# A change to a kernel

A Trainium2 kernel in raw Bass. Each change is traced through the code before it is run; then its result is given, and at the end why.

## The inputs

From the reference program:

~~~python
kernel_name = 'mk_adaln_ffn_d1_seqx_r4_ede8f9'
_drawn_inputs = setup_inputs
def setup_inputs(seed: int=0):
    np.random.seed(seed)
    _w = jnp.asarray
    def _rec_inputs():
        import jax
        import jax.numpy as jnp
        _rk = jax.random.key(seed)
        x = -0.000125 + 0.9999 * jax.random.normal(jax.random.fold_in(_rk, 1), (32, 256, 256), jnp.float32)
        _lenS = 256 - jax.random.randint(jax.random.fold_in(_rk, 7), (32,), 0, max(1, 256 // 4) + 1, jnp.int32)
        _lenS2 = 256 - jax.random.randint(jax.random.fold_in(_rk, 8), (32,), 0, max(1, 256 // 4) + 1, jnp.int32)
        cond_1024 = 0.00513981 + 1.0024 * jax.random.normal(jax.random.fold_in(_rk, 11), (32, 256), jnp.float32)
        return (x, cond_1024)
    x, cond_1024 = _rec_inputs()
    def _L0_cond_setup():
        import jax, jax.numpy as jnp
        import numpy as np
        IN_FEATURES = 256
        OUT_FEATURES = 256
        BATCH = 32
        SEQ = 256
        EPS = 1e-08
        key = jax.random.key(seed)
        k1, k2, k3 = jax.random.split(key, 3)
        Efou = jax.random.normal(k1, (BATCH, SEQ, IN_FEATURES), dtype=jnp.float32)
        y = jax.random.normal(k2, (BATCH, IN_FEATURES), dtype=jnp.float32)
        weight = jax.random.normal(k3, (IN_FEATURES, OUT_FEATURES), dtype=jnp.float32)
        return {'Efou': Efou, 'y': y, 'weight': weight}
    _L0_cond_all = _L0_cond_setup()
    _L0_cond_in = {k: v for k, v in _L0_cond_all.items() if k in ('weight',)}
    del _L0_cond_all
    def _L0_ffn_setup():
        import jax, jax.numpy as jnp
        import numpy as np
        B, S, D = (4, 512, 256)
        EXP = 4
        H = EXP * D
        E = 8
        TOP_K = 2
        key = jax.random.key(seed)
        ks = jax.random.split(key, 8)
        scale1 = 1.0 / np.sqrt(D)
        scale2 = 1.0 / np.sqrt(H)
        x = jax.random.normal(ks[0], (B, S, D), dtype=jnp.float32)
        W1 = jax.random.uniform(ks[1], (E, D, H), jnp.float32, -scale1, scale1)
        b1 = jax.random.uniform(ks[2], (E, H), jnp.float32, -scale1, scale1)
        W2 = jax.random.uniform(ks[3], (E, H, D), jnp.float32, -scale2, scale2)
        b2 = jax.random.uniform(ks[4], (E, D), jnp.float32, -scale2, scale2)
        Wr = jax.random.uniform(ks[5], (D, E), jnp.float32, -scale1, scale1)
        br = jax.random.uniform(ks[6], (E,), jnp.float32, -scale1, scale1)
        return {'input_emb': x, 'W1': W1, 'b1': b1, 'W2': W2, 'b2': b2, 'Wr': Wr, 'br': br}
    _L0_ffn_all = _L0_ffn_setup()
    _L0_ffn_in = {k: v for k, v in _L0_ffn_all.items() if k in ('W1', 'b1', 'W2', 'b2', 'Wr', 'br')}
    del _L0_ffn_all
    return {'x': x, 'cond_1024': cond_1024, 'L0_cond_weight': _L0_cond_in['weight'], 'L0_ffn_W1': _L0_ffn_in['W1'], 'L0_ffn_b1': _L0_ffn_in['b1'], 'L0_ffn_W2': _L0_ffn_in['W2'], 'L0_ffn_b2': _L0_ffn_in['b2'], 'L0_ffn_Wr': _L0_ffn_in['Wr'], 'L0_ffn_br': _L0_ffn_in['br']}
def setup_inputs(seed=0):
    import zlib
    import numpy as np
    out = dict(_drawn_inputs(seed))
    spreads = {}
    factors = {'L0_ffn_b1': 5.447, 'L0_ffn_b2': 4.419}
    for name, (base, spread) in spreads.items():
        noise = np.random.default_rng([zlib.crc32(name.encode()), seed]).standard_normal(out[name].shape)
        drawn = base * np.exp(spread * noise) if base else spread * noise
        out[name] = jnp.asarray(drawn.astype(out[name].dtype))
    for name, factor in factors.items():
        out[name] = (out[name] * factor).astype(out[name].dtype)
    return out
~~~

## The kernel

This version passes the check below. Parts that the changes do not touch are left out, as marked.

~~~python
import concourse.bass as bass
from concourse import mybir
from contextlib import ExitStack
def bass_adaln_moe_ffn(
    nc: bass.Bass,
    x: bass.AP,
    xT: bass.AP,
    condT: bass.AP,
    w: bass.AP,
    wT: bass.AP,
    wr: bass.AP,
    br: bass.AP,
# ... lines 13 to 17 left out
):
# ... lines 19 to 24 left out
    AX = mybir.AxisListType
    ds = bass.ds
    P = 128
    T, D = x.shape
    DC = D // P
    B = condT.shape[2]
    S = T // B
    ST = S // P
    NT = T // P
    E = br.shape[0]
    HC = b1.shape[2]
    NQ = experts.shape[1]
    CQ = HC // NQ
    QW = experts.shape[3]
    W1Q = DC * CQ * P
    TOPK = 2
    Q = (out.shape[0] - T) // P
    TB = Q * P
    UNITS = TOPK * T // P
    QB = 2
    TBT = QB * P
    NA = -(-(UNITS - 2 * E) // Q)
# ... lines 47 to 49 left out
    MOVED = (Q - QB) * NA
    N_SPARE = -(-(NSC + Q) // Q)
    NHALF = -(-LEFT // QB)
    NJ = -(-T // TB)
# ... lines 54 to 57 left out
    NHP = 3
# ... lines 59 to 62 left out
    NS = 4
    NX = 4
    NZ = 3
# ... lines 66 to 68 left out
    GT = U * ST
    NG = NT // GT
    HT = NT // 2
# ... lines 72 to 76 left out
    NTG = NT // TG
    HG = NTG // 2
    BG = 512 // P
    NSEG = 3 * E
    NJ1 = T // 2 // TB
    N1 = -(-(TOPK * T // 2 - E * (TB - 1)) // TB)
    NSC1 = N1 * Q
    NB_MIN = NA + -(-(UNITS - Q * NA) // QB)
    ACT_HI = (3, 6, 7)
    TAIL_HI = (0, 3, 6, 7)
    HPT = 3
    LATE_ACT = (8, 9, 12)
# ... lines 89 to 99 stand in the diff
    ctx = ExitStack()
    with ctx:
        def sb(name, shape, dt, stack=ctx):
            return stack.enter_context(nc.sbuf_tensor(name, shape, dt))
        def sem(name):
            return ctx.enter_context(nc.semaphore(name))
# ... lines 106 to 118 left out
        ident_r = sb("ident_r", [P, P], f32r)
# ... lines 120 to 157 left out
        before = sb("before", [P, P], bf16)
        ones_bf = sb("ones_bf", [P, P], bf16)
        ident_bf = sb("ident_bf", [P, P], bf16)
        ones = sb("ones", [P, NSEG], f32)
        carry = sb("carry", [P, E, HT], f32)
        incl = [sb(f"incl{r}", [P, E, HT], f32) for r in range(2)]
# ... lines 164 to 171 left out
        more = sb("more", [P, E, NJ], f32)
        count_e = sb("count_e", [P, E], f32)
        nb_e = sb("nb_e", [P, E], f32)
        full_e = sb("full_e", [P, E], f32)
        full_q = sb("full_q", [P, E], f32)
        ends = sb("ends", [P, NSEG], f32)
        full_from = sb("full_from", [P, E], f32)
# ... lines 179 to 189 left out
        steps = sb("steps", [P, NJ], f32)
        blocks = sb("blocks", [P, MAXB + 1], f32)
        ended = sb("ended", [P, MAXB + 1], f32)
        row_no = sb("row_no", [P, 1], f32)
# ... lines 194 to 236 left out
        hot = sb("hot", [P, TOPK, HT, 2, E, 2], bf16, stage_b)
# ... lines 238 to 248 left out
        psum = ctx.enter_context(nc.psum_tensor("psum", [P, 8, 512], f32))
        bank = [psum[:, i, :] for i in range(8)]
        d_ps, dr_ps = bank[0], bank[1]
        m_ps = [bank[2 + c] for c in range(DC)]
        m_late_ps = [bank[3][:, 0:HB * E], bank[2][:, 0:HB * E]]
        z_ps = [psum[:, (4 + ST * u) % 8:(4 + ST * u) % 8 + ST, 0:ZW] for u in range(NZ)]
        def z_at(b):
            return z_ps[b % NZ if b < HB else (b + 1) % 2]
        side = bank[2]
        rank_ps = side[:, 0:E * HT].rearrange("p (e n) -> p e n", e=E)
        total_ps = side[:, E * HT:2 * E * HT].rearrange("p (e n) -> p e n", e=E)
        col_ps, table_ps = side[:, 0:NTG], side[:, NTG:NTG + NSC]
        pick_ps = bank[3].rearrange("p (k n e) -> p k n e", k=4, e=E)
        prefer_ps, bias_ps, tie_ps, rest_ps = [pick_ps[:, k] for k in range(4)]
        rank_sum_ps = bank[3][:, 0:HT * E].rearrange("p (n e) -> p n e", e=E)
# ... lines 264 to 269 stand in the diff
            into = [bank[0], bank[1], side, side][g // BG]
            return into[:, (g % BG) * P:(g % BG + 1) * P]
        def parts_before(g):
            if g == HG - 1:
                return HG
            return min((g // BG + 1) * BG, HG - 1) if g < HG else (g // BG + 1) * BG
        h_ps = [bank[i] for i in range(HPT)]
        y_ps = [bank[NHP + q] for q in range(Q)]
        zt_ps = [bank[NHP + Q + c] for c in range(DC)]
# ... lines 279 to 301 left out
        s_zps = sem("s_zps")
# ... lines 303 to 316 left out
        s_block = sem("s_block")
# ... lines 318 to 321 left out
        s_hot = sem("s_hot")
        s_hot2 = sem("s_hot2")
# ... lines 324 to 329 left out
        s_part = sem("s_part")
        s_psb = sem("s_psb")
        s_tab = sem("s_tab")
        s_dec = sem("s_dec")
        s_early = sem("s_early")
        s_blocks = sem("s_blocks")
        s_idx_early = sem("s_idx_early")
        s_idx = sem("s_idx")
        s_raw = [sem(f"s_raw{k}") for k in range(NQ)]
        s_whi = sem("s_whi")
        s_wlo = sem("s_wlo")
# ... lines 341 to 346 stand in the diff
        s_zhi = sem("s_zhi")
        s_zlo = sem("s_zlo")
        s_rnext = sem("s_rnext")
        s_rcur = sem("s_rcur")
# ... lines 351 to 367 left out
        def tiles_of(b, tail):
            return QB * b + MOVED if tail else Q * b
        def by_tile(a):
            return a.rearrange("p e n -> p n e")
        def last_of(eng):
            eng.wait_ge(s_blocks, N_BLOCKS)
            return eng.value_load(n_blocks[0:1, 1:2], min_val=NB_MIN - 1 - NA, max_val=MAXB - 1 - NA) + NA
        def row_hot_at(g):
            if g < HG:
                return early_row_hot[g][:]
            return row_hot[(LATE_DVE + LATE_ACT).index(g)][:]
        def is_early(b):
            return isinstance(b, int) and b < N1
        def row_of(b):
            return z_row[b % 2] if is_early(b) else z_row[0]
        def y_at(b):
# ... lines 384 to 392 stand in the diff
            return isinstance(b, int) and b < N1 - 1 and c in ACT_HI
        def hhi_act(b, c, tail):
            if tail:
                return b * len(TAIL_HI) + (N1 - 1) * len(ACT_HI) - NA * len(TAIL_HI) + TAIL_HI.index(c) + 1
            return b * len(ACT_HI) + ACT_HI.index(c) + 1
        def expert_of(eng, b):
            if is_early(b):
                eng.wait_ge(s_early, N_EARLY)
                return eng.value_load(early_expert[0:1, b:b + 1], min_val=0, max_val=E - 1)
            if isinstance(b, int):
                eng.wait_ge(s_blocks, N_BLOCKS)
            return eng.value_load(block_expert[0:1, ds(b, 1)], min_val=0, max_val=E - 1)
        def segment_of(eng, b):
            if is_early(b):
                return eng.value_load(early_expert[0:1, b:b + 1], min_val=0, max_val=E - 1)
            return eng.value_load(block_segment[0:1, ds(b, 1)], min_val=0, max_val=NSEG - 1)
        block = ctx.enter_context(nc.Block())
        @block.sync
        def _(sp):
# ... lines 412 to 428 left out
            sp.dma_start(br_rep[:], br.rearrange("(a e) -> a e", a=1).to_broadcast([P, E])).then_inc(s_bias, 16)
# ... lines 430 to 433 left out
            def load_d(i):
# ... lines 435 to 438 left out
                sp.dma_start(d_rep[:, u // U, u % U:u % U + end - first].rearrange("p b z -> p (b z)"),
                             d_rows[first:end, :].rearrange("(a b) z -> a (b z)", a=1)
                             .to_broadcast([P, (end - first) * ZW])).then_inc(s_drep[i], 16)
# ... lines 442 to 460 left out
            sp.dma_start(b2_all[:].rearrange("p e d -> p (e d)"),
                         b2.rearrange("(a e) d -> a (e d)", a=1).to_broadcast([P, E * D])).then_inc(s_expert_bias, 16)
            sp.wait_ge(s_wf, HB * N_FOLD)
            load_weights(0, 1)
            sp.wait_ge(s_xs, B * DC)
# ... lines 466 to 483 left out
        def _(pool):
# ... lines 485 to 488 left out
            pool.memset(ones[:], 1.0).then_inc(s_const, 1)
# ... lines 490 to 502 left out
            pool.iota(steps[:], pattern=[[TB, NJ]], base=0, channel_multiplier=0, **exact).then_inc(s_const, 1)
# ... lines 504 to 506 left out
            pool.iota(row_no[:], pattern=[[0, 1]], base=1, channel_multiplier=1, **exact).then_inc(s_const, 1)
# ... lines 508 to 510 left out
            pool.tensor_copy(ident_r[:], ident[:]).then_inc(s_const, 1)
# ... lines 512 to 514 left out
            def x_lo_of(b):
                pool.wait_ge(s_xhi, b + 1)
                pool.tensor_tensor(out=x_lo[b % NX][:], in0=x_s[b % NS][:], in1=x_hi[b % NX][:].bitcast(f32),
                                   op=ALU.subtract).then_inc(s_xlo, 1)
            def router_columns(b):
                if b >= 2:
                    pool.wait_ge(s_zps, b - 1)
                pool.tensor_copy(w_m[b % 2][:, :, :, D:ZW], m_all[:, :, :, b * E:(b + 1) * E]).then_inc(s_wm, 1)
            def folded_weights(b):
                if b >= HB + NW:
                    pool.wait_ge(s_zps, b - NW + 1)
                if b in D_PIECES:
                    pool.wait_ge(s_drep[D_PIECES.index(b)], 16)
                pool.tensor_tensor(out=w_f[b % NW][:, :, 0:D], in0=w_sb[:],
                                   in1=d_rep[:, b // U % 2, b % U:b % U + 1, 0:D].to_broadcast([P, DC, D]),
                                   op=ALU.mult).then_inc(s_wf, 1)
                pool.tensor_copy(w_f[b % NW][:, :, D:ZW], m_f32[:, :, b - HB, :]).then_inc(s_wf, 1)
# ... lines 532 to 537 left out
            for b in range(2, HB):
                x_lo_of(b)
                router_columns(b)
            pool.wait_ge(s_mf32, DC)
            for b in range(HB, B):
                folded_weights(b)
            def fetch(b, index, rows):
                for q in range(Q):
# ... lines 546 to 552 stand in the diff
            def gather(b, tail=False):
                tiles = QB if tail else Q
                pool.tensor_copy(idx_get[:, 0:tiles], idx_all[:, ds(tiles_of(b, tail), tiles)]).then_inc(s_idxg, 1)
                pool.wait_ge(s_spare, Q * 16)
                pool.wait_ge(s_idxg, b - 1)
                for q in range(tiles):
                    pool.indirect_dma_start(
                        out=z_row[0][:, q, :], out_offset=None, in_=z_rows,
                        in_offset=bass.IndirectOffsetOnAxis(ap=idx_get[:, q:q + 1], axis=0)).then_inc(s_get, 16)
            def row_free(b):
                pool.wait_ge(s_zt, b + 1)
                pool.wait_ge(s_rnext, b + 1)
            def y_ready(b, tail=False):
                pool.wait_ge(s_y, tiles_of(b + 1, tail))
                if tail:
                    pool.wait_ge(s_put, b * (16 * QB) + 16 * (Q + MOVED))
# ... lines 569 to 575 left out
            def scatter_add(b, tail=False):
                tiles = QB if tail else Q
# ... lines 578 to 585 left out
            pool.memset(idx_put[:], 0).then_inc(s_idxp, N1 - 1)
            pool.wait_ge(s_idxg, N1 - 1)
            pool.wait_ge(s_idxp, N1 - 1)
            pool.wait_ge(s_zst[0], 16)
# ... lines 590 to 601 stand in the diff
                    rows_written()
                    pool.wait_ge(s_spare, Q * 16)
                    fetch(b + 1, idx_all, z_rows)
                if b == 1:
# ... lines 606 to 626 left out
            pool.wait_ge(s_put, last * (16 * QB) + 16 * (Q + MOVED))
            pool.tensor_copy(idx_last[:, 0:QB], idx_all[:, ds(tiles_of(last, True), QB)]).then_inc(s_idx_last, 1)
# ... lines 629 to 635 left out
        def _(act):
            act.wait_ge(s_const, 8)
            act.activation(tables[:], zero[:, 0:1], ACT.Sqrt).then_inc(s_tables, 1)
            def x_s_of(b):
                j = b // XG
                if b % XG == 0:
                    act.wait_ge(s_x[j % NXS], (j // NXS + 1) * 16)
                for c in range(DC):
                    act.activation(x_s[b % NS][:, c, :], x_slot(j)[:, c, (b % XG) * S:(b % XG + 1) * S],
                                   ACT.Copy, scale=ys[:, c, b:b + 1]).then_inc(s_xs, 1)
            def x_hi_of(b):
                act.wait_ge(s_xs, (b + 1) * DC)
                act.activation(x_hi[b % NX][:], x_s[b % NS][:], ACT.Copy).then_inc(s_xhi, 1)
            act.wait_ge(s_ys, 1)
            def z_copy(b):
                act.wait_ge(s_zps, b + 1)
                g, u = b // U, b % U
                if b == (NG - 1) * U:
                    act.wait_ge(s_zst[0], 16)
                act.activation(z_of_group[g][:, u * ST:(u + 1) * ST, :], z_at(b), ACT.Copy).then_inc(s_zcopy, 1)
            def exps(g):
                act.wait_ge(s_pick, g * N_PICK + 3)
                act.activation(expo[:, 0:GT], logit[:, 0:GT], ACT.Exp).then_inc(s_exp, 1)
# ... lines 659 to 661 left out
            for b in range(HB):
                if b >= NS:
                    act.wait_ge(s_xlo, b - NS + 1)
                if b >= 1:
                    x_s_of(b)
                if b > NX:
                    act.wait_ge(s_zps, b - NX)
# ... lines 669 to 672 left out
            act.wait_ge(s_zps, HB - NX)
# ... lines 674 to 682 left out
            def row_hot_of(n):
                act.wait_ge(s_part, HG)
                act.wait_ge(s_away, (n + 1) * TG * TOPK)
                act.activation(row_hot_at(LATE_ACT[n]), away[:], ACT.Relu, bias=ones[:, 0:1],
                               scale=-1.0).then_inc(s_rowhot2, 1)
            def hot_scaled(r, k):
                act.wait_ge(s_hot, 2 * (r + 1))
                act.activation(hot[:, k, :, 1], hot[:, k, :, 0], ACT.Copy, scale=row_no[:, 0:1]).then_inc(s_hot2, 1)
            def partial_of(g):
                act.wait_ge(s_part, parts_before(g))
                act.activation(partial[:, g * P:(g + 1) * P], part_at(g),
                               ACT.Copy, scale=weight_j[:, g:g + 1]).then_inc(s_psb, 1)
            def col_of_of(r, o, a):
                act.wait_ge(s_column, 2 * r + o + 1)
                tiles = slice(0, NT if r else HT)
                act.activation(col_of[:, tiles, a, :, o], by_tile(column[o][:, :, tiles]), ACT.Copy,
                               bias=float(o)).then_inc(s_colof, 1)
            def weights_hi(b, k, seg, fresh):
                act.wait_ge(s_raw[k], seg * 16 + 16)
                if not fresh:
                    act.wait_ge(s_h2, (b - 1) * HC + (k + 1) * CQ)
                act.activation(w_hi[k][:], raw[k][:], ACT.Copy).then_inc(s_whi, 1)
            def z_hi_of(b, fresh, width=TB):
                act.wait_ge(s_zt, b + 1)
                if not fresh:
                    act.wait_ge(s_h1, b * HC)
                for c in range(DC):
                    act.activation(z_hi[:, c, 0:width], zt_ps[c][:, 0:width], ACT.Copy).then_inc(s_zhi, 1)
# ... lines 711 to 756 left out
            def block_of_act(b, fresh, tail=False, final=False):
# ... lines 758 to 763 left out
                for c in range(HC):
# ... lines 765 to 773 left out
                    if c == 0:
                        weights_hi(b, 2, seg, fresh)
                    if c == 1 and tail:
                        weights_hi(b, 3, seg, fresh)
                    if c == (2 if tail else 1):
                        act.wait_ge(s_rcur, b + 1)
                        for q in range(QB if tail else Q):
                            act.activation(b2_r[:, q, :], b2_all[:, ds(e, 1), :].rearrange("p a d -> p (a d)"),
                                           ACT.Copy, scale=r_cur[:, q:q + 1]).then_inc(s_b2r, 1)
                    if c == 2 and not tail:
                        weights_hi(b, 3, seg, fresh)
                    if c == (5 if wide else 4) and not final:
                        weights_hi(b + 1, 0, seg_next, False)
                    if c == 5 and not wide:
                        weights_hi(b + 1, 1, seg_next, False)
                    if is_early(b):
                        second_half(b, c)
                if final:
                    return
                z_hi_of(b + 1, False, width)
                if wide:
                    weights_hi(b + 1, 1, seg_next, False)
# ... lines 796 to 828 stand in the diff
                block_of_act(b, False)
            last = last_of(act)
            with act.Fori(NA, last) as b:
                block_of_act(b, False, True)
            block_of_act(last, False, True, True)
        @block.vector
        def _(dve):
# ... lines 836 to 841 left out
            step(dve.tensor_scalar(ys[:], cond_sb[:], float(D) ** -0.5, None, ALU.mult), s_ys)
# ... lines 843 to 845 left out
            def w_m_lo(u):
                for c in range(DC):
                    dve.tensor_tensor(out=w_m[u][:, 1, c, 0:D], in0=w_sb[:, c, :],
                                      in1=w_m[u][:, 0, c, 0:D].bitcast(f32), op=ALU.subtract).then_inc(s_w, 1)
# ... lines 850 to 863 left out
            def router_factors(n):
                some = slice(n * HB, (n + 1) * HB)
                dve.tensor_tensor(out=dwr[:, n], in0=dT[:, :, some].unsqueeze(3).to_broadcast([P, DC, HB, E]),
                                  in1=wr_sb[:].unsqueeze(2).to_broadcast([P, DC, HB, E]), op=ALU.mult).then_inc(s_d, 1)
# ... lines 868 to 871 left out
            for c in range(DC):
                dve.tensor_copy(d_sb[:, c * P:(c + 1) * P], dr_ps[0:B, c * P:(c + 1) * P]).then_inc(s_drow, 1)
            dve.wait_ge(s_m, 1)
            for c in range(DC):
                dve.tensor_copy(m_all[:, 0, c, :], m_ps[c][:, 0:HB * E]).then_inc(s_w, 1)
            dve.wait_ge(s_w, 5 * DC)
            for c in range(DC):
                dve.tensor_tensor(out=m_all[:, 1, c, :], in0=m_ps[c][:, 0:HB * E],
                                  in1=m_all[:, 0, c, :].bitcast(f32), op=ALU.subtract).then_inc(s_w, 1)
            dve.wait_ge(s_w, 6 * DC)
            router_factors(1)
            def late_columns():
# ... lines 884 to 887 left out
                dve.tensor_copy(prefer_ps, prefer[:].unsqueeze(1).to_broadcast([P, GT, E])).then_inc(s_pickc, 1)
                dve.wait_ge(s_bias, 2 * 16)
                dve.tensor_copy(bias_ps, br_rep[:].unsqueeze(1).to_broadcast([P, GT, E])).then_inc(s_pickc, 1)
            def z_of(b):
                dve.wait_ge(s_zps, b + 1)
                g, u = b // U, b % U
                if b in D_PIECES:
                    dve.wait_ge(s_drep[D_PIECES.index(b)], 16)
                dve.tensor_tensor(out=z_of_group[g][:, u * ST:(u + 1) * ST, :], in0=z_at(b),
                                  in1=d_rep[:, g % 2, u:u + 1, :].to_broadcast([P, ST, ZW]), op=ALU.mult).then_inc(s_z, 1)
            def pick_step(n, g):
# ... lines 899 to 913 left out
                if n == 1:
                    dve.wait_ge(s_z, min(g + 1, 2) * U)
                    if g == 2:
                        dve.wait_ge(s_zcopy, B - HB)
# ... lines 918 to 966 left out
            def signal(ins, s):
                done[s.name] = done.get(s.name, 0) + 1
                ins.then_inc(s, 1)
            def by_expert(a, n):
                return a.unsqueeze(2).to_broadcast([P, E, n])
            def position(n, r):
# ... lines 973 to 997 left out
                if n == 8:
                    dve.tensor_scalar(over[:, 0], place[:], float(P), None, ALU.is_ge).then_inc(s_place, 1)
                    signal(dve.tensor_scalar(over[:, 1], place[:], float(P), None, ALU.is_lt), s_place)
                    done[s_place.name] += 1
                if n == 9:
                    dve.scalar_tensor_tensor(out=neg_row[:], in0=over[:, 0], scalar=float(P), in1=place[:],
                                             op0=ALU.mult, op1=ALU.subtract).then_inc(s_negrow, 1)
                    signal(dve.scalar_tensor_tensor(out=row[:] if r else row_ps, in0=over[:, 0], scalar=-float(P),
                                                    in1=place[:], op0=ALU.mult, op1=ALU.add), s_place)
                if n in (10, 11):
                    if r:
                        dve.wait_ge(s_part, HG)
                    o = 11 - n
                    dve.tensor_tensor(out=hot[:, :, :, 0, :, o], in0=picks[:, :, half, :],
                                      in1=over[:, 1 - o].unsqueeze(3).to_broadcast([P, TOPK, HT, E]),
                                      op=ALU.mult).then_inc(s_hot, 1)
# ... lines 1014 to 1016 left out
            def row_hot_of(r, g):
                if r:
                    dve.wait_ge(s_part, HG)
                t = (g - r * HG) * TG
                dve.tensor_tensor(out=row_hot_at(g).rearrange("p t k r -> p k t r"),
                                  in0=iota_row[:].unsqueeze(1).unsqueeze(1).to_broadcast([P, TOPK, TG, P]),
                                  in1=(row[:] if r else row_ps)[:, :, t:t + TG].unsqueeze(3).to_broadcast([P, TOPK, TG, P]),
# ... lines 1024 to 1041 stand in the diff
                                         in1=ends[:, 0:E].unsqueeze(1).to_broadcast([P, N1, E]), op=ALU.is_ge), s_block)
                dve.tensor_copy(blocks_to[:, 0:E], ends[:, 0:E]).then_inc(s_early, 1)
                last(s_block)
                signal(dve.tensor_reduce(ended[:, 0:N1], past[:], AX.X, ALU.add), s_block)
                for k in range(NQ):
# ... lines 1047 to 1049 left out
            def first_column(r):
# ... lines 1051 to 1054 left out
                signal(dve.scalar_tensor_tensor(out=at_first[:, :, tiles], in0=by_expert(full_from[:], n), scalar=float(Q),
                                                in1=col_i[:, :, tiles], op0=ALU.mult, op1=ALU.add), s_block)
            def beyond(r, o):
                tiles = slice(0, NT if r else HT)
                n = NT if r else HT
                if r:
                    dve.wait_ge(s_colof, 4)
                dve.wait_ge(s_dec, 1)
                signal(dve.scalar_tensor_tensor(out=column[o][:, :, tiles], in0=col_i[:, :, tiles], scalar=float(o),
                                                in1=by_expert(full_q[:], n), op0=ALU.add, op1=ALU.is_ge), s_block)
# ... lines 1065 to 1074 left out
            def in_tails(o):
                signal(dve.scalar_tensor_tensor(out=in_tail, in0=col_i[:], scalar=float(o), in1=by_expert(whole_q[:], NT),
                                                op0=ALU.add, op1=ALU.is_ge), s_block)
            def tail_jump(o):
                last(s_block)
                signal(dve.tensor_tensor(out=in_tail, in0=in_tail, in1=by_expert(jump_tail[:], NT), op=ALU.mult), s_block)
# ... lines 1081 to 1083 left out
            for b in range(HB):
                z_of(b)
                if b == NZ - 1:
# ... lines 1087 to 1089 left out
                if b >= U:
                    for n in PICK[b % U]:
                        pick_step(n, 0)
            for n in range(1, N_PICK + 1):
                pick_step(n, 1)
# ... lines 1095 to 1114 stand in the diff
                              1.0, None, ALU.add).then_inc(s_colof, 2)
            row_hot_of(0, 7)
            dve.wait_ge(s_colps, 1)
            step(dve.tensor_copy(col_j[:, 0:HG], col_ps[:, 0:HG]), s_colj)
            dve.tensor_tensor(out=col_hot_early[:], in0=iota_col[:, 0:NSC1].unsqueeze(1).to_broadcast([P, HG, NSC1]),
                              in1=col_j[:, 0:HG].unsqueeze(2).to_broadcast([P, HG, NSC1]),
# ... lines 1121 to 1124 left out
            def second_half(n):
# ... lines 1126 to 1162 left out
                if n == 36:
                    last(s_block)
                    dve.tensor_tensor(out=late_e[:], in0=nb_e[:], in1=full_e[:], op=ALU.subtract).then_inc(s_block, 1)
# ... lines 1166 to 1176 left out
                if n == 37:
                    last(s_block)
                    dve.tensor_tensor_scan(given_to[:], ones[:, 0:E], give[:], 0.0, ALU.mult, ALU.add).then_inc(s_block, 1)
# ... lines 1180 to 1197 left out
                if n == 39:
# ... lines 1199 to 1204 left out
                    dve.tensor_scalar(whole_q[:], late_e[:], float(Q), None, ALU.mult).then_inc(s_block, 1)
                    dve.tensor_tensor(out=jump[:], in0=ends[:, E - 1:2 * E - 1], in1=ends[:, 0:E],
                                      op=ALU.subtract).then_inc(s_block, 1)
# ... lines 1208 to 1211 left out
                    dve.tensor_scalar(jump[:], jump[:], float(Q), None, ALU.mult).then_inc(s_block, 1)
# ... lines 1213 to 1248 left out
                if n == 52:
                    signal(dve.tensor_tensor(out=past_late[:], in0=blocks[:].unsqueeze(2).to_broadcast([P, MAXB + 1, NSEG]),
                                             in1=ends[:].unsqueeze(1).to_broadcast([P, MAXB + 1, NSEG]), op=ALU.is_ge), s_block)
                    dve.tensor_copy(blocks_to[:, E:NSEG], ends[:, E:NSEG]).then_inc(s_blocks, 1)
                    dve.tensor_copy(n_blocks[:, 0:1], ends[:, NSEG - 1:NSEG]).then_inc(s_blocks, 1)
                    dve.tensor_scalar(n_blocks[:, 1:2], ends[:, NSEG - 1:NSEG], -1.0 - NA, None, ALU.add).then_inc(s_blocks, 1)
# ... lines 1255 to 1257 left out
                if n == 54:
                    last(s_block)
                    dve.tensor_scalar(block_segment[:], ended[:], float(NSEG - 1), None, ALU.min).then_inc(s_blocks, 1)
# ... lines 1261 to 1281 left out
            def weights_lo(b, k):
                dve.wait_ge(s_whi, b * NQ + k + 1)
                dve.tensor_tensor(out=w_lo[k][:], in0=raw[k][:], in1=w_hi[k][:].bitcast(f32),
                                  op=ALU.subtract).then_inc(s_wlo, 1)
            def z_lo_of(b, width=TB):
                for c in range(DC):
                    dve.wait_ge(s_zhi, b * DC + c + 1)
                    dve.tensor_tensor(out=z_lo[:, c, 0:width], in0=zt_ps[c][:, 0:width], in1=z_hi[:, c, 0:width].bitcast(f32),
                                      op=ALU.subtract).then_inc(s_zlo, 1)
            def take_weights(b, fresh, tail=False):
# ... lines 1292 to 1296 left out
                dve.tensor_copy(r_next[:, 0:tiles],
                                row_of(b)[:, 0:tiles, ds(e + D, 1)].rearrange("p q a -> p (q a)")).then_inc(s_rnext, 1)
            def y_of(b, counted=s_y, tail=False):
                tiles = QB if tail else Q
                dve.wait_ge(s_b2r, tiles_of(b + 1, tail))
                if tail:
                    dve.wait_ge(s_put, b * (16 * QB) + 16 * (Q + MOVED))
                else:
                    dve.wait_ge(s_put, (b if isinstance(b, int) and b < N1 - 1 else b + 1) * (16 * Q))
                for q in range(tiles):
                    if q < tiles - 1:
                        dve.wait_ge(s_rows_done, b * (tiles - 1) + q + 1 + (NA * (Q - QB) if tail else 0))
# ... lines 1309 to 1317 left out
            def block_of_dve(b, fresh, tail=False, final=False):
# ... lines 1319 to 1328 left out
                for c in range(HC):
# ... lines 1330 to 1340 left out
                    dve.tensor_tensor(out=h_lo[i][:, 0:width], in0=h[c % NHP][:, 0:width], in1=h_hi[i][:, 0:width].bitcast(f32),
                                      op=ALU.subtract).then_inc(s_hlo, 1)
# ... lines 1343 to 1374 left out
            dve.wait_ge(s_put, last_block * (16 * QB) + 16 * (Q + MOVED + QB))
            dve.tensor_copy(r_cur[:], r_next[:]).then_inc(s_rcur, 1)
        @block.tensor
        def _(pe):
# ... lines 1379 to 1398 left out
            def project_plain(b, tiles=range(ST)):
                if 0 in tiles:
                    pe.wait_ge(s_xs, (b + 1) * DC)
                    pe.wait_ge(s_wf, (b - HB + 1) * N_FOLD)
                    if b < HB + 2:
                        pe.wait_ge(s_z, (b - HB) * 2 + HB - 2)
                    else:
                        pe.wait_ge(s_zcopy, b - HB - 1)
                for j in tiles:
                    for c in range(DC):
                        ins = pe.matmul(z_at(b)[:, j, :], x_s[b % NS][:, c, j * P:(j + 1) * P], w_f[b % NW][:, c, :],
                                        start=(c == 0), stop=(c == DC - 1))
                if ST - 1 in tiles:
                    ins.then_inc(s_zps, 1)
            def project(b):
# ... lines 1414 to 1417 left out
                if b >= NZ:
                    pe.wait_ge(s_z, b - NZ + 1)
# ... lines 1420 to 1427 left out
                ins.then_inc(s_zps, 1)
# ... lines 1429 to 1439 left out
            def parts(r, g):
                if g in LATE_ACT:
                    pe.wait_ge(s_rowhot2, LATE_ACT.index(g) + 1)
                else:
                    pe.wait_ge(s_rowhot, (tuple(range(HG)) + LATE_DVE).index(g) + 1)
                rows = row_hot_at(g)
                if g >= HG + BG:
                    pe.wait_ge(s_psb, HG + BG)
                for t in range(TG):
                    for k in range(TOPK):
                        ins = pe.matmul(part_at(g)[t * JW:(t + 1) * JW, :],
                                        hot[:, k, (g - r * HG) * TG + t].rearrange("p s e o -> p (s e o)"),
                                        rows[:, t, k, :], start=(k == 0), stop=(k == TOPK - 1))
                ins.then_inc(s_part, 1)
            def columns(r):
                pe.wait_ge(s_colof, 4 * (r + 1))
                for g in range(NTG if r else HG):
                    ins = pe.matmul(col_ps[:, g:g + 1],
                                    col_of[:, g * TG:(g + 1) * TG].rearrange("p t s e o -> p (t s e o)"),
                                    ident_bf[:, 0:1], start=True, stop=True)
                ins.then_inc(s_colps, 1)
            def table(r):
                groups, width = (NTG, NSC) if r else (HG, NSC1)
                pe.wait_ge(s_colhot, 1 + 4 * r)
                for g in range(groups):
                    pe.wait_ge(s_psb, g + 1)
# ... lines 1466 to 1479 stand in the diff
                if b == AT_PARTS:
# ... lines 1481 to 1489 stand in the diff
                if (b, c) == (7, 6):
                    pe.wait_ge(s_hot2, 2 * TOPK)
                    for g in range(HG, HG + BG):
                        parts(1, g)
                if (b, c) == (8, 6):
                    for g in range(HG + BG, NTG):
                        parts(1, g)
                if (b, c) == (10, 6):
                    pe.wait_ge(s_psb, NTG)
# ... lines 1499 to 1510 stand in the diff
                return part[c // CQ][:, o:o + P]
            def w2(part, c):
                o = W1Q + (c % CQ) * D
                return part[c // CQ][:, o:o + D]
            def first_product(b, c, fresh, tail):
                width, n_h = (TBT, HPT) if tail else (TB, HP)
                if c % CQ == 0:
                    pe.wait_ge(s_wlo, (b + 1) * NQ + c // CQ + 1)
# ... lines 1519 to 1535 left out
            def second_product(b, c, fresh, tail):
                tiles = QB if tail else Q
                pe.wait_ge(s_hlo, b * HC + c + 1)
                if c == 0 and fresh:
                    pe.wait_ge(s_zcopy, B - HB)
# ... lines 1541 to 1547 left out
            def last_products(b, lag):
                for q in range(QB):
                    for c in range(HC - lag, HC):
                        pe.wait_ge(s_hlo, b * HC + c + 1)
                        ins = rows_of_product(c, q)
                        if q == QB - 1:
                            ins.then_inc(s_h2, 1)
                        elif c == HC - 1:
                            ins.then_inc(s_rows_done, 1)
            def block_of_pe(b, fresh, tail=False, final=False):
# ... lines 1558 to 1563 left out
                        second_product(b, c - lag, fresh, tail)
                    if is_early(b):
                        second_half(b, c)
                if final:
                    last_products(b, lag)
# ... lines 1569 to 1576 stand in the diff
                block_of_pe(b, False)
            last = last_of(pe)
            with pe.Fori(NA, last) as b:
                block_of_pe(b, False, True)
            block_of_pe(last, False, True, True)
def kernel(**inputs):
# ... lines 1583 to 1586 left out
    P = 128
    Q = 3
    a = {k: _np.asarray(v) for k, v in inputs.items()}
    x = a["x"]
    B, S, D = x.shape
    w = a["L0_cond_weight"]
    W1, W2 = a["L0_ffn_W1"], a["L0_ffn_W2"]
    E, _, H = W1.shape
    HC, DC, NQ = H // P, D // P, 4
# ... lines 1596 to 1622 left out
~~~

## The check

Each version is built for the chip and then run in the instruction-level simulator with its race detector on. The run must end, and the outputs must be finite and agree with the reference within bounds. A version can fail by a data race, a semaphore race, a deadlock, NaN or inf, wrong values, a read of memory that it has not written, or a refusal by the build. The simulator fills memory that was never written with NaN and refuses most reads of bytes that still belong to an earlier tile.

## Change 1, to the kernel above

~~~diff
--- before.py
+++ after.py
@@ -89,11 +89,10 @@
     LATE_DVE = tuple(g for g in range(HG, NTG) if g not in LATE_ACT)
     HB = B // 2
     AT_RANK = HB + 3
-    AT_PARTS = HB + 11
+    AT_SCALED = (HB + 7, HB + 8)
+    AT_PARTS = HB + 10
+    AT_MORE_PARTS = HB + 12
     AT_COLUMN = HB + 12
-    AT_TABLE = HB + 13
-    AT_LAST_PART = HB + 13
-    AT_WEIGHTS = HB + 13
     INIT = 8
     z_rows = nc.dram_tensor("z_rows", (T + TB, ZW), f32, kind="Internal").ap()
     d_rows = nc.dram_tensor("d_rows", (B, ZW), f32, kind="Internal").ap()
@@ -264,6 +263,8 @@
         over_ps = bank[3][:, HT * E:HT * E + 2 * TOPK * HT].rearrange("p (a k n) -> p a k n", a=2, k=TOPK)
         row_ps = bank[3][:, HT * E + 2 * TOPK * HT:HT * E + 3 * TOPK * HT].rearrange("p (k n) -> p k n", k=TOPK)
         ahead_ps = total_ps.bitcast(i32)
+        n_rows = HT * E + 3 * TOPK * HT
+        count_ps, full_ps = bank[3][:, n_rows:n_rows + E], bank[3][:, n_rows + E:n_rows + 2 * E]
         def part_at(g):
             if g == HG - 1:
                 return bank[3][:, 0:P]
@@ -341,6 +342,7 @@
         s_idxg = sem("s_idxg")
         s_idxp = sem("s_idxp")
         s_get = sem("s_get")
+        s_first = [sem(f"s_first{q}") for q in range(Q)]
         s_hhi_act = sem("s_hhi_act")
         s_put = sem("s_put")
         s_zt = sem("s_zt")
@@ -384,9 +386,12 @@
             return y[b % 2] if isinstance(b, int) and b < N1 - 1 else y[0]
         def rows_here(eng, b, tail=False):
             if tail:
-                eng.wait_ge(s_get, b * (16 * QB) + 16 * (QB + MOVED + Q - QB))
+                eng.wait_ge(s_get, b * (16 * QB) + 16 * (QB + MOVED - QB))
+            elif isinstance(b, int) and b == 0:
+                for q in range(Q):
+                    eng.wait_ge(s_first[q], 16)
             else:
-                eng.wait_ge(s_get, (b + 1) * (16 * Q))
+                eng.wait_ge(s_get, b * (16 * Q))
         def act_hi(b, c, tail=False):
             if tail:
                 return c in TAIL_HI
@@ -546,7 +551,7 @@
                     pool.indirect_dma_start(
                         out=row_of(b)[:, q, :], out_offset=None, in_=rows,
                         in_offset=bass.IndirectOffsetOnAxis(ap=index[:, b * Q + q:b * Q + q + 1], axis=0)
-                    ).then_inc(s_get, 16)
+                    ).then_inc(s_get if b else s_first[q], 16)
             def rows_written():
                 for g in range(2, NG):
                     pool.wait_ge(s_zst[g], 16)
@@ -590,12 +595,12 @@
             pool.wait_ge(s_zst[1], 16)
             pool.wait_ge(s_idx_early, 1)
             fetch(0, idx_early, z_rows[0:T // 2, :])
-            pool.wait_ge(s_get, 16 * Q)
+            rows_here(pool, 0)
             fetch(1, idx_early, z_rows[0:T // 2, :])
             for b in range(N1):
                 row_free(b)
                 if b + 2 < N1:
-                    pool.wait_ge(s_get, (b + 2) * 16 * Q)
+                    rows_here(pool, b + 1)
                     fetch(b + 2, idx_early, z_rows[0:T // 2, :])
                 if b + 1 == N1:
                     pool.wait_ge(s_idx, 2)
@@ -796,33 +801,33 @@
             for b in range(HB, HB + NS - 1):
                 act.wait_ge(s_zps, b - NS + 1)
                 x_s_of(b)
-            for b in range(HB, B):
-                if b == AT_LAST_PART:
-                    for g in range(BG, HG - 1):
-                        partial_of(g)
+            for b in range(HB, B - NZ):
                 z_copy(b)
-                if b == AT_LAST_PART:
-                    partial_of(HG - 1)
-                if b == AT_WEIGHTS:
-                    act.wait_ge(s_part, HG)
-                    expert_of(act, 0)
-                    seg_first = segment_of(act, 0)
-                    weights_hi(0, 0, seg_first, True)
-                    weights_hi(0, 1, seg_first, True)
+                if b in AT_SCALED:
+                    hot_scaled(0, AT_SCALED.index(b))
                 if b == AT_PARTS:
                     for g in range(BG):
                         partial_of(g)
-                if b + NS - 1 < B:
-                    act.wait_ge(s_zps, b)
-                    x_s_of(b + NS - 1)
+                act.wait_ge(s_zps, b)
+                x_s_of(b + NS - 1)
+                if b == HB:
+                    exps(1)
                 if b == AT_COLUMN:
                     for a in range(2):
                         col_of_of(0, 0, a)
-                if b == HB:
-                    exps(1)
+            for g in range(BG, HG):
+                partial_of(g)
+            act.wait_ge(s_part, HG)
+            expert_of(act, 0)
+            seg_first = segment_of(act, 0)
+            weights_hi(0, 0, seg_first, True)
+            weights_hi(0, 1, seg_first, True)
+            z_copy(B - 3)
+            z_copy(B - 2)
             act.wait_ge(s_bias, N_BIAS * 16)
             act.wait_ge(s_expert_bias, 2 * 16)
             z_hi_of(0, True)
+            z_copy(B - 1)
             for b in range(N1):
                 block_of_act(b, b == 0)
             with act.Fori(N1, NA) as b:
@@ -1024,18 +1029,20 @@
                                   op=ALU.is_equal).then_inc(s_rowhot, 1)
             def full_blocks(n):
                 if n == 1:
-                    c1 = incl[0][:, :, HT - 1]
-                    signal(dve.tensor_tensor(out=more[:, :, 0:NJ1], in0=by_expert(c1, NJ1),
-                                             in1=steps[:, 1:NJ1 + 1].unsqueeze(1).to_broadcast([P, E, NJ1]), op=ALU.is_ge), s_block)
+                    signal(dve.tensor_copy(count_ps, incl[0][:, :, HT - 1]), s_block)
                     return
                 last(s_block)
                 if n == 2:
-                    signal(dve.tensor_reduce(full_e[:], more[:, :, 0:NJ1], AX.X, ALU.add), s_block)
+                    signal(dve.tensor_tensor(out=more[:, :, 0:NJ1], in0=by_expert(count_ps, NJ1),
+                                             in1=steps[:, 1:NJ1 + 1].unsqueeze(1).to_broadcast([P, E, NJ1]), op=ALU.is_ge), s_block)
                 if n == 3:
-                    signal(dve.tensor_tensor_scan(ends[:, 0:E], ones[:, 0:E], full_e[:], 0.0, ALU.mult, ALU.add), s_block)
-                    dve.tensor_scalar(full_q[:], full_e[:], float(Q), None, ALU.mult).then_inc(s_dec, 1)
+                    signal(dve.tensor_reduce(full_ps, more[:, :, 0:NJ1], AX.X, ALU.add), s_block)
                 if n == 4:
-                    signal(dve.tensor_tensor(out=full_from[:], in0=ends[:, 0:E], in1=full_e[:], op=ALU.subtract), s_block)
+                    signal(dve.tensor_tensor_scan(ends[:, 0:E], ones[:, 0:E], full_ps, 0.0, ALU.mult, ALU.add), s_block)
+                    dve.tensor_scalar(full_q[:], full_ps, float(Q), None, ALU.mult).then_inc(s_dec, 1)
+                if n == 5:
+                    signal(dve.tensor_tensor(out=full_from[:], in0=ends[:, 0:E], in1=full_ps, op=ALU.subtract), s_block)
+                    signal(dve.tensor_copy(full_e[:], full_ps), s_block)
             def early_tables():
                 last(s_block)
                 signal(dve.tensor_tensor(out=past[:], in0=blocks[:, 0:N1].unsqueeze(2).to_broadcast([P, N1, E]),
@@ -1095,20 +1102,16 @@
             dve.wait_ge(s_pick, 2 * N_PICK)
             for n in (1, 2, 4, 5, 6, 7, 8, 9, 10, 11, 12):
                 position(n, 0)
-            dve.wait_ge(s_hot, 2)
-            for k in range(TOPK):
-                dve.tensor_scalar(hot[:, k, :, 1], hot[:, k, :, 0], row_no[:, 0:1], None, ALU.mult).then_inc(s_hot2, 1)
             last(s_place)
-            for n in range(1, 5):
+            for n in range(1, 6):
                 row_hot_of(0, n - 1)
                 full_blocks(n)
-            row_hot_of(0, 4)
+            row_hot_of(0, 5)
+            row_hot_of(0, 6)
             first_column(0)
             beyond(0, 0)
-            row_hot_of(0, 5)
+            beyond(0, 1)
             early_column(0)
-            beyond(0, 1)
-            row_hot_of(0, 6)
             early_column(1)
             dve.wait_ge(s_column, 2)
             dve.tensor_scalar(col_of[:, 0:HT, :, :, 1], by_tile(column[1][:, :, 0:HT]).unsqueeze(2).to_broadcast([P, HT, 2, E]),
@@ -1466,14 +1469,7 @@
                     ins = pe.matmul(table_ps[:, 0:width], partial[:, g * P:(g + 1) * P], (col_hot if r else col_hot_early)[:, g, :],
                                     start=(g == 0), stop=(g == groups - 1))
                 ins.then_inc(s_tab, 1)
-            for b in range(HB, B):
-                if b == AT_TABLE + 1:
-                    project_plain(b, range(1))
-                    columns(0)
-                    parts(0, HG - 1)
-                    table(0)
-                    project_plain(b, range(1, ST))
-                    continue
+            for b in range(HB, B - NZ):
                 project_plain(b)
                 if b == AT_RANK:
                     ranks(0)
@@ -1481,9 +1477,16 @@
                     pe.wait_ge(s_hot2, TOPK)
                     for g in range(BG):
                         parts(0, g)
-                if b == AT_TABLE:
+                if b == AT_MORE_PARTS:
                     for g in range(BG, HG - 1):
                         parts(0, g)
+            project_plain(B - 3, range(1))
+            columns(0)
+            parts(0, HG - 1)
+            table(0)
+            project_plain(B - 3, range(1, ST))
+            pe.wait_ge(s_whi, 2)
+            project_plain(B - 2)
             def second_half(b, c):
                 if (b, c) == (3, 1):
                     ranks(1)
@@ -1499,12 +1502,14 @@
                     columns(1)
                 if (b, c) == (11, 7):
                     table(1)
+            def transpose_tile(b, q, c):
+                return pe.transpose(zt_ps[c][:, q * P:(q + 1) * P].bitcast(f32r),
+                                    row_of(b)[:, q, c * P:(c + 1) * P].bitcast(f32r), ident_r[:])
             def transpose_z(b, tail=False):
                 rows_here(pe, b, tail)
                 for c in range(DC):
                     for q in range(QB if tail else Q):
-                        ins = pe.transpose(zt_ps[c][:, q * P:(q + 1) * P].bitcast(f32r),
-                                           row_of(b)[:, q, c * P:(c + 1) * P].bitcast(f32r), ident_r[:])
+                        ins = transpose_tile(b, q, c)
                 ins.then_inc(s_zt, 1)
             def w1(part, c, dc):
                 o = dc * CQ * P + (c % CQ) * P
@@ -1569,8 +1574,15 @@
                     return
                 for c in range(HC - lag, HC):
                     second_product(b, c, fresh, tail)
+            pe.wait_ge(s_first[0], 16)
+            project_plain(B - 1, range(1))
             pe.wait_ge(s_zcopy, B - HB - 1)
-            transpose_z(0)
+            for q in range(Q):
+                pe.wait_ge(s_first[q], 16)
+                for c in range(DC):
+                    ins = transpose_tile(0, q, c)
+            ins.then_inc(s_zt, 1)
+            project_plain(B - 1, range(1, ST))
             for b in range(N1):
                 block_of_pe(b, b == 0)
             with pe.Fori(N1, NA) as b:
~~~

### Trace

1. Hunks in order.
 - Constants: AT_SCALED=(23,24), AT_PARTS=26, AT_MORE_PARTS=AT_COLUMN=28. AT_TABLE, AT_LAST_PART and AT_WEIGHTS go.
 - `count_ps`, `full_ps`: new views in bank 3.
 - `s_first[0..2]`: new semaphores. `fetch(0)` uses them, and `rows_here` drops 48 from `s_get`.
 - Pool: two waits become `rows_here`.
 - ACT: loop ends at B-NZ, `hot_scaled(0,·)` is added, weights are split before 0/1, and the last three `z_copy` calls move.
 - DVE: `full_blocks` has five steps, the `hot` scaling is removed, and `row_hot_of`/`beyond` are reordered.
 - PE: projections 29, 30, 31 are unrolled around the table, the weights and the transposes of block 0.

2. Numbers: T=8192, B=32, HB=16, NT=64, HT=32, E=8, Q=3, TB=384, NJ1=10, N1=14. Bank 3 as four [n, 8] planes of 128 gives GT=16, so U=8 and NG=4. HG=8, BG=4. Late `z_at(b)` is `z_ps[(b+1)%2]`: b=29 uses banks 4,5; b=30 uses 6,7; b=31 uses 4,5. `zt_ps` is banks 6,7, `y_ps` 3,4,5, `h_ps` 0,1,2.

3. Bank 3 columns: rank sums 0..255, `over_ps` 256..383, `row_ps` 384..447, so `n_rows`=448, count 448..455, full 456..463. They fit in 512. `rest_ps` covers 384..511, but `dve.wait_ge(s_pick, 2 * N_PICK)` is passed first, and `row_ps` already reuses that range.

4. Can PE collide in bank 3? `parts(0, 7)` writes columns 0..127 there and waits for `s_rowhot` 8. `row_hot_of(0, 7)` comes after `full_blocks(5)` and the `early_column` chain. The last `full_ps` readers signal `s_block` and `s_dec`, and `beyond` waits on `s_dec`. Groups 0..3 go to bank 0 and 4..6 to bank 1.

5. `full_blocks`: n=1 writes count and signals. n=2 does `last(s_block)`, then compares. n=3 reduces to `full_ps`. n=4 scans, with one PSUM input, and makes `full_q`. n=5 subtracts, with one PSUM input, and copies `full_e`. Each is fp32, and VectorE takes at most one PSUM tensor input, as the Trainium skill's PSUM page says. Every read follows a `last`. Two more `s_block` signals are counted through `signal` into `done`. The wait inside `first_column` is in lines left out.

6. Row-hot order is 0,1,2,3,4 in the loop, then 5, 6, then 7. PE's `index(g) + 1` expects exactly this. `beyond(0, 1)` now precedes `early_column(0)`. It writes only `column[1]`, with inputs `col_i` and `full_q`. The body of `early_column` is not printed. `dve.wait_ge(s_column, 2)` still stands before the reads.

7. `hot_scaled(0,k)`: `act.wait_ge(s_hot, 2)` covers both writes by position 10 and 11. Is `row_no` ready, given that ACT waited only for `s_const` 8? ACT inherits order through `s_hot` and `s_zps`; the latter rest on pool work issued after the constants. Products are at most 128, exact in bf16. PE's `s_hot2` >= 2 follows. Second-half DVE writes to `hot` wait for `s_part` HG. Removing `dve.wait_ge(s_hot, 2)` takes away only the guard of the removed readers.

8. Could ACT's wait at b=23 lock? DVE's positions need `ranks(0)` after projection 19 and `exps(1)`, done at b=16. Neither needs ACT past 23.

9. ACT loop b=16..28: `x_s_of(b+3)` ends at 31, after `s_zps` >= 28, so slot 31%4=3 last held b=27, whose projection is finished. At b=26 `partial_of(0..3)` wants `s_part` 4, given by PE after projection 26. At 28 it needs `s_column`, from DVE, with no cycle. After the loop, groups 4..6 want `s_part` 7 and group 7 wants 8.

10. PE tail: projection 29 needs `s_zcopy` >= 12; copies 16..28 give 13. `columns(0)` wants `s_colof` 4: two from ACT at b=28, two from DVE. `parts(0, 7)` allows partial 7, then the table. Second tile: `s_zps`=30. Then `s_whi` >= 2.

11. Does `s_whi` close a cycle? SP issues `load_weights(0, 1)` after `s_wf` >= HB*N_FOLD, which includes `folded_weights(31)`. That waits for `s_zps` >= 32-NW. For a rotating buffer with NW at least 2 this is at most 30, reached by projection 29, which precedes the `s_whi` wait. NW is left out. The table depends on ACT's partials, issued before the weights.

12. Projection 30 needs `s_zcopy` 13: met. ACT then copies 29 (14) and 30 (15). PE waits for `s_first[0]`; the pool's fetch needs `s_zst[0]`, `s_zst[1]` and `s_idx_early`, none of them fed by projection 31 in printed lines. Tile 0 of 31 needs `s_zcopy` 14, which frees banks 4,5. The transposes need 15, which frees banks 6,7.

13. `z_hi_of(0, True)` waits for `s_zt` 1, raised before tile 1 of 31. So ACT cannot block PE, and PE's tile 1 then lets `z_copy(31)` run. Reads of 6,7 overlap tile 1's writes, which go to bank 5 only. `second_product` fresh waits for `s_zcopy` 16 before bank 3,4,5 outputs.

14. `z_hi` and `z_lo` are now written before projection 31 ends. Could they alias `x_s` or `w_f`? The allocations are left out, so no printed overlap exists. `w_hi` and `z_row` were already written around the last projections.

15. `s_get`: fetch(b) for b>=1 gives 48 each, so block b needs 48b; b=1 needs 48, b=13 needs 624. Tail: old b*32+16*(MOVED+3), new b*32+16*MOVED, exactly 48 less. Pool waits before fetch(b+2): 48(b+1), which is all earlier fetches, so one batch is in flight. `s_first[q]` each serve a single DMA waited to the full 16. `row_free(0)` still guards `z_row[0]` before fetch(2). Other direct waits on `s_get`, if any, are not printed; printed users go through `rows_here`.

16. Forecast: no fault is met in the printed lines. The riskiest new access is the block 0 transpose into banks 6,7 amid the last projections, closed by `pe.wait_ge(s_zcopy, B - HB - 1)`. Remaining risk is aliasing of `z_hi` and unseen depths such as NW. A pass is expected.

Verdict before the run: it passes the check (chance of passing: 79 in 100).

### Result

The version passed the check.

## Why change 1 passed

A near version failed with a semaphore race:

~~~text
SemaphoreRace: PE (I-6864) waits for semaphore $180 s_get >= 16, which can be met by Pool (I-984) (incremented it to 16) and also by Pool (I-990) (incremented it to 48): on hardware the wait may pass after either.
~~~

From that version to this one:

~~~diff
--- before.py
+++ after.py
@@ -343,4 +343,5 @@
         s_idxp = sem("s_idxp")
         s_get = sem("s_get")
+        s_first = [sem(f"s_first{q}") for q in range(Q)]
         s_hhi_act = sem("s_hhi_act")
         s_put = sem("s_put")
@@ -386,7 +387,10 @@
         def rows_here(eng, b, tail=False):
             if tail:
-                eng.wait_ge(s_get, b * (16 * QB) + 16 * (QB + MOVED + Q - QB))
+                eng.wait_ge(s_get, b * (16 * QB) + 16 * (QB + MOVED - QB))
+            elif isinstance(b, int) and b == 0:
+                for q in range(Q):
+                    eng.wait_ge(s_first[q], 16)
             else:
-                eng.wait_ge(s_get, (b + 1) * (16 * Q))
+                eng.wait_ge(s_get, b * (16 * Q))
         def act_hi(b, c, tail=False):
             if tail:
@@ -548,5 +552,5 @@
                         out=row_of(b)[:, q, :], out_offset=None, in_=rows,
                         in_offset=bass.IndirectOffsetOnAxis(ap=index[:, b * Q + q:b * Q + q + 1], axis=0)
-                    ).then_inc(s_get, 16)
+                    ).then_inc(s_get if b else s_first[q], 16)
             def rows_written():
                 for g in range(2, NG):
@@ -592,10 +596,10 @@
             pool.wait_ge(s_idx_early, 1)
             fetch(0, idx_early, z_rows[0:T // 2, :])
-            pool.wait_ge(s_get, 16 * Q)
+            rows_here(pool, 0)
             fetch(1, idx_early, z_rows[0:T // 2, :])
             for b in range(N1):
                 row_free(b)
                 if b + 2 < N1:
-                    pool.wait_ge(s_get, (b + 2) * 16 * Q)
+                    rows_here(pool, b + 1)
                     fetch(b + 2, idx_early, z_rows[0:T // 2, :])
                 if b + 1 == N1:
@@ -1482,10 +1486,6 @@
             table(0)
             project_plain(B - 3, range(1, ST))
-            pe.wait_ge(s_whi, CQ)
-            project_plain(B - 2, range(1))
-            pe.wait_ge(s_get, 16)
-            project_plain(B - 2, range(1, ST))
-            pe.wait_ge(s_get, 2 * 16)
-            project_plain(B - 1, range(1))
+            pe.wait_ge(s_whi, 2)
+            project_plain(B - 2)
             def second_half(b, c):
                 if (b, c) == (3, 1):
@@ -1503,10 +1503,12 @@
                 if (b, c) == (11, 7):
                     table(1)
+            def transpose_tile(b, q, c):
+                return pe.transpose(zt_ps[c][:, q * P:(q + 1) * P].bitcast(f32r),
+                                    row_of(b)[:, q, c * P:(c + 1) * P].bitcast(f32r), ident_r[:])
             def transpose_z(b, tail=False):
                 rows_here(pe, b, tail)
                 for c in range(DC):
                     for q in range(QB if tail else Q):
-                        ins = pe.transpose(zt_ps[c][:, q * P:(q + 1) * P].bitcast(f32r),
-                                           row_of(b)[:, q, c * P:(c + 1) * P].bitcast(f32r), ident_r[:])
+                        ins = transpose_tile(b, q, c)
                 ins.then_inc(s_zt, 1)
             def w1(part, c, dc):
@@ -1573,6 +1575,12 @@
                 for c in range(HC - lag, HC):
                     second_product(b, c, fresh, tail)
+            pe.wait_ge(s_first[0], 16)
+            project_plain(B - 1, range(1))
             pe.wait_ge(s_zcopy, B - HB - 1)
-            transpose_z(0)
+            for q in range(Q):
+                pe.wait_ge(s_first[q], 16)
+                for c in range(DC):
+                    ins = transpose_tile(0, q, c)
+            ins.then_inc(s_zt, 1)
             project_plain(B - 1, range(1, ST))
             for b in range(N1):
~~~

The place where this version could most easily have broken is block 0's fetch. PE now uses single tiles of it, while its three indirect DMAs are in flight together. In the near version all three raised `s_get`, and PE ran `pe.wait_ge(s_get, 16)`. The message names that wait: Pool I-984 can bring the semaphore to 16, and Pool I-990 is another increment that can meet it. So the wait did not say which tile had landed. That the two instructions are fetches of different tiles is likely; the message gives the engine, ids and values, not the tiles.

The DMA page gives the rule: DMAs in flight together that share a semaphore can fill each other's count, so a count of 16 shows that one given DMA has landed only where every other increment of the semaphore is ordered after the wait or after that DMA's own increments.

Here `.then_inc(s_get if b else s_first[q], 16)` gives each tile its own semaphore, and `pe.wait_ge(s_first[q], 16)` stands before that tile's transposes. Because block 0 no longer adds 48 to `s_get`, the other targets fall by 48: `eng.wait_ge(s_get, b * (16 * Q))` for full blocks, and 16*QB+16*MOVED+16*(Q-QB) becomes 16*MOVED in the tail. Pool's `rows_here(pool, 0)` and `rows_here(pool, b + 1)` wait for the whole previous batch, so the fetches they stand before never share a partial count with that batch.

On a chip. No chip run of this version is shown, and a pass in the simulator leaves that open.

The trace in hindsight. Step 15 decided it: "`s_first[q]` each serve a single DMA waited to the full 16", with the 48 taken off every later target. Recounted: block 1 needs 48, block 13 needs 624, the tail 32b+16*MOVED.

Step 9 holds where it says "ends at 31, after `s_zps` >= 28": the last trip, b=28, waits for `s_zps` 28, and its slot needs projection 27 finished, which is exactly count 28.

Step 11 rested on the unseen NW, step 6 on the unseen `early_column`, step 7 on an inherited order for `row_no`, step 14 on unseen allocations. The pass settles these for the simulator.

To carry over. When a consumer starts to use single pieces of a batch of DMAs in flight together, check that each piece has its own semaphore waited to the full 16, and that every remaining target on the old semaphore that counted the moved increments drops by what was moved off it.
